# A change to a kernel

A Trainium2 kernel in Tile. Each change is traced through the code before it is run; then its result is given, and at the end why.

## The inputs

From the reference program:

~~~python
kernel_name = 'mk_prb_d2_jaxref_r4_28a8d3'
~~~

The reference program's inputs, by name, type and shape:

~~~text
L0_attn_hidden_states: float32 [4, 512, 512]
L0_attn_position_ids: int32 [4, 512]
L0_attn_q_w: float32 [512, 512]
L0_attn_k_w: float32 [512, 512]
L0_attn_v_w: float32 [512, 512]
L0_attn_o_w: float32 [512, 512]
L0_attn_W1: float32 [32, 16, 16]
L0_attn_b1: float32 [32, 1, 16]
L0_attn_ttt_norm_weight: float32 [32, 16]
L0_attn_ttt_norm_bias: float32 [32, 16]
L0_attn_ttt_lr_weight: float32 [32, 1, 512]
L0_attn_ttt_lr_bias: float32 [32, 1]
L0_attn_learnable_token_idx: float32 [16]
L0_attn_post_norm_weight: float32 [512]
L0_attn_post_norm_bias: float32 [512]
L0_ffn_gate_w: float32 [1408, 512]
L0_ffn_up_w: float32 [1408, 512]
L0_ffn_down_w: float32 [512, 1408]
L0_ffn_gate_s: float32 [1408]
L0_ffn_up_s: float32 [1408]
L0_ffn_down_s: float32 [512]
L1_attn_W_DKV: float32 [512, 128]
L1_attn_b_DKV: float32 [128]
L1_attn_W_UK: float32 [128, 2048]
L1_attn_b_UK: float32 [2048]
L1_attn_W_UV: float32 [128, 2048]
L1_attn_b_UV: float32 [2048]
L1_attn_W_DQ: float32 [512, 384]
L1_attn_b_DQ: float32 [384]
L1_attn_W_UQ: float32 [384, 2048]
L1_attn_b_UQ: float32 [2048]
L1_attn_W_QR: float32 [128, 64]
L1_attn_W_KR: float32 [128, 64]
L1_attn_W_O: float32 [2048, 512]
L1_attn_b_O: float32 [512]
L1_ffn_gate_up_proj: float32 [4, 512, 1024]
L1_ffn_down_proj: float32 [4, 512, 512]
~~~

## The kernel

This version passes the check below. Parts that the changes do not touch are left out, as marked.

~~~python
import math
from contextlib import ExitStack
from itertools import chain
import numpy as np
import concourse.bass as bass
import concourse.tile as tile
from concourse import mybir
from concourse.masks import make_identity
from concourse._compat import with_exitstack
F32 = mybir.dt.float32
AF = mybir.ActivationFunctionType
ALU = mybir.AluOpType
AX = mybir.AxisListType
PSUM = bass.MemoryType.PSUM
P = 128
B, L, HS = 4, 512, 512
NT = B * L
NC = HS // P
NH, HD, K = 32, 16, 16
NM = L // K
NG = 16
W2 = NG * HD
CH = 4
CT = CH * K
NCHUNK = NM // CH
CW = B * CT
# ... lines 27 to 34 stand in the diff
NI = INTER // P
H, D, KVC, QC, RD = 16, 128, 128, 384, 64
HALF = RD // 2
THETA = 10000.0
NHG = 4
HPG = H // NHG
KQ = P - HALF
E, EI = 4, 512
@with_exitstack
def trunk_kernel(ctx: ExitStack, tc: tile.TileContext, a: dict, out: bass.AP):
    nc = tc.nc
    const = ctx.enter_context(tc.tile_pool(name="const", bufs=1))
    def load(pool, name, shape, src=None, eng=None):
        t = pool.tile(shape, F32, tag=name, name=name)
        (eng or nc.sync).dma_start(out=t, in_=a[name] if src is None else src)
        return t
    ident = const.tile([P, P], F32, tag="ident", name="ident")
    make_identity(nc, ident)
    eps_ln = const.tile([P, 1], F32, tag="eps_ln", name="eps_ln")
    nc.vector.memset(eps_ln, LN_EPS)
    dram = ctx.enter_context(tc.tile_pool(name="dram", bufs=1, space=bass.MemoryType.DRAM))
    yd = dram.tile([B, L, HS], F32, tag="yd", name="yd")
    xe_d = dram.tile([2 * NCHUNK, P, NC, E, 32], F32, tag="xe_d", name="xe_d")
    lat_d = dram.tile([1 + QC // P, P, B, NCHUNK, CT], F32, tag="lat_d", name="lat_d")
    bo = const.tile([P, HS], F32, tag="bo", name="bo")
# ... lines 60 to 63 left out
    with ExitStack() as px:
        one = px.enter_context(tc.tile_pool(name="b_one", bufs=1))
        wk = px.enter_context(tc.tile_pool(name="b_wk", bufs=2))
        ps_pj = px.enter_context(tc.tile_pool(name="b_pspj", bufs=2, space=PSUM))
        ps_ff = px.enter_context(tc.tile_pool(name="b_psff", bufs=2, space=PSUM))
        ps_dn = px.enter_context(tc.tile_pool(name="b_psdn", bufs=1, space=PSUM))
        ps_st = px.enter_context(tc.tile_pool(name="b_psst", bufs=1, space=PSUM))
        quarters = [slice(32 * q, 32 * q + 32) for q in range(4)]
        def mm(out, lhsT, rhs, start=True, stop=True):
            nc.tensor.matmul(out, lhsT=lhsT, rhs=rhs, start=start, stop=stop, skip_group_check=True)
        def psum():
            return ps_pj.tile([P, 512], F32, tag="pj", name="pj")
        xTs, xns = {}, {}
        def load_rows(t, src, ch, u):
            for b2 in range(2):
                nc.sync.dma_start(
                    out=t[b2 * CT : (b2 + 1) * CT, :], in_=src[2 * u + b2, ch * CT : (ch + 1) * CT, :]
                )
        def row_norm(dst, src, nm):
            st = wk.tile([P, 6], F32, tag="ln_st", name=f"ln_st{nm}")
            mv = wk.tile([P, 2], F32, tag="ln_mv", name=f"ln_mv{nm}")
            nc.vector.bn_stats(out=st, in_=src)
            nc.vector.bn_aggr(out=mv, in_=st)
            rs = wk.tile([P, 1], F32, tag="ln_rs", name=f"ln_rs{nm}")
            nc.scalar.activation(rs, mv[:, 1:2], AF.Sqrt, bias=eps_ln, scale=1.0)
            nc.vector.reciprocal(rs, rs)
            nc.vector.tensor_scalar(dst, src, mv[:, 0:1], rs, ALU.subtract, ALU.mult)
        def transposed(src):
            pt = psum().rearrange("p (c t) -> p c t", c=NC)
            for c in range(NC):
                nc.tensor.transpose(pt[:, c, :], src[:, c * P : (c + 1) * P], ident)
            return pt
        def norm_rows(ch):
            for u in range(2):
                xt = wk.tile([P, HS], F32, tag="xt", name=f"xt{ch}_{u}", bufs=4)
                load_rows(xt, a["x"], ch, u)
                row_norm(xt, xt, f"{ch}_{u}")
                xns[ch, u] = xt
        def norm_turn(ch):
            xTs[ch] = wk.tile([P, NC, CW], F32, tag="xT", name=f"xT{ch}", bufs=3)
            for u in range(2):
                nc.scalar.copy(xTs[ch][:, :, u * P : (u + 1) * P], transposed(xns.pop((ch, u))))
                yield 0.6
        norm_rows(0)
        wk_w = load(one, "wk", [P, NC, HS], a["wk"].rearrange("(c p) o -> p c o", p=P))
        wvl = one.tile([P, NC, HS + NS * 4], F32, tag="wv", name="wvl")
        wv_w = wvl[:, :, :HS]
# ... lines 111 to 113 left out
        row = {nm: wk.tile([P, HS], F32, tag="yf", name=f"row_{nm}", bufs=4)[:1] for nm in ("gamma", "beta", "dsc", "small")}
        rows_small = row["small"][:, : P + K]
        for name in ("gamma", "beta"):
            nc.scalar.dma_start(
                out=row[name].rearrange("o (be al x) -> o be al x", be=NC, al=4),
                in_=by_head(name).rearrange("al be h d -> be al (h d)").unsqueeze(0),
            )
        nc.scalar.dma_start(out=rows_small[:, :P], in_=a["lrb"].rearrange("p o -> o p"))
        nc.scalar.dma_start(out=rows_small[:, P:], in_=a["tok"].unsqueeze(0))
        bones = load(one, "bones", [P, P], eng=nc.scalar)
        m2 = load(one, "m2", [P, 2], eng=nc.scalar)
        gamma_row = wk.tile([P, HS], F32, tag="xr", name="gamma_row")
        gbeta_row = one.tile([P, HS], F32, tag="gbeta_row", name="gbeta_row")
        lrw = load(one, "lrw", [P, NC, P], a["lrw"].rearrange("(c p) m -> p c m", p=P))
        wq_w = load(one, "wq", [P, NC, HS], a["wq"].rearrange("(c p) o -> p c o", p=P))
        one_row = one.tile([1, P], F32, tag="one_row", name="one_row")
        nc.vector.memset(one_row, 1.0)
        def spread_row(dst, src):
            pr = psum()[:, : src.shape[-1]]
            mm(pr, one_row, src)
# ... lines 134 to 141 left out
        for h in range(2):
            r = slice(4 * h, 4 * h + 4)
# ... lines 144 to 146 left out
            for j, name in enumerate(("gamma", "b1")):
                nc.gpsimd.dma_start(out=tok8[r, j], in_=by_head(name)[:, :, h].rearrange("al be d -> be al d"))
        w0 = one.tile([P, NC, HD], F32, tag="w0", name="w0")
        for al in range(4):
            for h in range(2):
                src = a["W1"].rearrange("p (be bp h d) -> p be bp h d", be=4, bp=2, h=2)
                p0 = 32 * al + 16 * h
                nc.gpsimd.dma_start(out=w0[p0 : p0 + 16], in_=src[32 * al : 32 * al + 16, :, 0, h, :])
# ... lines 155 to 159 left out
        nc.vector.tensor_mul(wv_w, wv_w, gamma_row.unsqueeze(1).to_broadcast([P, NC, HS]))
        nc.vector.tensor_copy(
            wvl[:, :, HS:].rearrange("p c (s al) -> p c s al", s=NS),
# ... lines 163 to 166 left out
        for _ in norm_turn(0):
            pass
        rows_d = [dram.tile([CH, NS, K, B, RW], F32, tag=f"rows{ch}", name=f"rows{ch}") for ch in range(NCHUNK)]
        z_d = [dram.tile([NC * P, B, CT], F32, tag=f"z{ch}", name=f"z{ch}") for ch in range(NCHUNK)]
        k1, q1, rows = {}, {}, {}
        def features(ch, w, got, tag, bufs):
            t = got[ch] = wk.tile([P, NC, CW], F32, tag=tag, name=f"{tag}_{ch}", bufs=bufs)
            for be in range(NC):
                pp = psum()[:, :CW]
                for c in range(NC):
                    mm(pp, w[:, c, be * P : (be + 1) * P], xTs[ch][:, c, :], c == 0, c == NC - 1)
                nc.scalar.copy(t[:, be, :], pp)
                yield 1.72
# ... lines 180 to 183 left out
        def token_tile(ch, u):
            t = wk.tile([P, NS, RW], F32, tag="rows", name=f"rows_{ch}_{u}")
            view = t.rearrange("p (be h) x -> p be h x", h=2)
            tcols = slice(u * P, (u + 1) * P)
            def split(ap):
                return ap.rearrange("p (be al h d) -> p be al h d", be=NC, al=4, h=2)
            pk = psum()
            for be in range(NC):
                nc.tensor.transpose(pk[:, be * P : (be + 1) * P], k1[ch][:, be, tcols], ident)
            for h in range(2):
                nc.scalar.copy(
                    view[:, :, h, 0:64].rearrange("p be (al d) -> p be al d", d=HD), split(pk)[:, :, :, h, :]
                )
            yield 0.6
            half = HS // 2
            for e2, cols in enumerate((slice(0, half), slice(half, HS + NS * 4))):
                n = cols.stop - cols.start
                pv = psum()[:, :n]
                for c in range(NC):
                    mm(pv, xTs[ch][:, c, tcols], wvl[:, c, cols], c == 0, c == NC - 1)
                part = slice(2 * e2, 2 * e2 + 2)
                for h in range(2):
                    nc.vector.tensor_add(
                        view[:, part, h, 64:128].rearrange("p be (al d) -> p be al d", d=HD),
                        pv[:, :half].rearrange("p (be al h d) -> p be al h d", be=2, al=4, h=2)[:, :, :, h, :],
                        split(gbeta_row)[:, part, :, h, :],
                    )
                yield n / 149
            pl = pv[:, half:].rearrange("p (s al) -> p s al", s=NS)
# ... lines 213 to 220 left out
            yield 0.0
        def spread(ap):
            return ap.unsqueeze(2).to_broadcast([P, NG, HD])
        def prepare(n):
# ... lines 225 to 230 left out
            for h in range(2):
                nc.gpsimd.tensor_scalar_mul(sk[:, :, :, h, :], at(k1[ch], slice(0, P)), m2[:, h : h + 1])
            for al, r in enumerate(quarters):
# ... lines 234 to 241 left out
            return dict(
                sk=sk.rearrange("p b be h t -> p (b be) (h t)"), km=km.rearrange("p b al h d -> p (b al) (h d)"), kv=kv
            )
        def weights_out(n):
            flat = wacc.rearrange("p b be d -> p (b be) d")
            for al, r in enumerate(quarters):
                (nc.vector.tensor_copy if al < 2 else nc.scalar.copy)(wq_bd[r, :, al, :HD], flat[r])
# ... lines 249 to 252 left out
        def first_product(n, pre):
            pz = ps_st.tile([P, NG, 2 * HD], F32, tag="pz", name=f"pz_{n}")
            mm(pz[:, :, :HD], bones, gsum.rearrange("p b al d -> p (b al) d"), True, False)
            for b in range(B):
                for be, r in enumerate(quarters):
                    mm(
# ... lines 259 to 265 left out
        def gradient(n, pz, pre):
            z = pz[:, :, :HD]
            s = wk.tile([P, NG], F32, tag="s", name=f"s_{n}")
            nc.vector.tensor_reduce(s, z, AX.X, ALU.add)
            xh = wk.tile([P, NG, HD], F32, tag="xh", name=f"xh_{n}", bufs=1)
            nc.vector.scalar_tensor_tensor(xh, spread(s), -1.0 / HD, z, ALU.mult, ALU.add)
# ... lines 272 to 274 left out
            nc.vector.tensor_reduce(v, sq, AX.X, ALU.add)
            r = wk.tile([P, NG], F32, tag="r", name=f"r_{n}")
            nc.scalar.activation(r, v, AF.Sqrt, bias=eps_ttt, scale=1.0 / HD)
# ... lines 278 to 284 left out
            nc.vector.tensor_mul(
                by_batch(pair[:, 0]),
                by_batch(xh),
                g2.rearrange("p al d -> p (al d)").unsqueeze(1).to_broadcast([P, B, 4 * HD]),
# ... lines 289 to 292 left out
            nc.vector.tensor_reduce(
                s12.rearrange("p k g -> p (k g)"), pair.rearrange("p k g d -> p (k g) d"), AX.X, ALU.add
            )
            u = wk.tile([P, NG, HD], F32, tag="u", name=f"u_{n}", bufs=1)
            nc.vector.scalar_tensor_tensor(u, spread(s12[:, 0, :]), -1.0 / HD, pair[:, 0], ALU.mult, ALU.add)
            nc.vector.tensor_mul(xh, xh, spread(s12[:, 1, :]))
            nc.vector.scalar_tensor_tensor(u, xh, -1.0 / HD, u, ALU.mult, ALU.add)
# ... lines 300 to 302 left out
        def update(n, g, pre):
            for be, r in enumerate(quarters):
                (nc.vector.tensor_copy if be < 2 else nc.scalar.copy)(g_bd[r, :, be, :], g[r])
            for b in range(B):
                for al, r in enumerate(quarters):
                    mm(
# ... lines 309 to 315 left out
            nc.vector.scalar_tensor_tensor(flat, g, ntok, flat, ALU.mult, ALU.add)
        zch, zbs = {}, {}
        def queries_out(n, wh):
            po = ps_st.tile([P, NC, 4, K + 1], F32, tag="pso", name=f"pso_{n}")
            for b, r in enumerate(quarters):
                for be in range(NC):
                    mm(po[r, be, :, :K], wh[:, 4 * b + be, :], wq_bd[:, 4 * b + be, :, HD:], be == 0, False)
            return po
        def out_operands(n, g, pz):
# ... lines 325 to 327 left out
            for be, r in enumerate(quarters):
                nc.vector.scalar_tensor_tensor(
# ... lines 330 to 332 left out
                    mneg[r].unsqueeze(1).to_broadcast([32, NG, K]),
                    ALU.add,
                    ALU.mult,
                )
            return gh
        def emit_out(n, po, gh):
            ch, i = divmod(n, CH)
            for al in range(4):
                for b, r in enumerate(quarters):
                    mm(
# ... lines 343 to 353 left out
            if i == CH - 1:
                dst = z_d[ch].rearrange("(x hd) b t -> hd x b t", hd=32)
                for b, r in enumerate(quarters):
# ... lines 357 to 361 left out
        dsc = one.tile([P, HS], F32, tag="dsc", name="dsc")
        nc.gpsimd.dma_start(out=row["dsc"], in_=a["dsc"].unsqueeze(0))
        hid, yf = {}, {}
        def gate_up(ch, i):
            if i == 0:
                hid[ch] = wk.tile([P, NI, CW], F32, tag="hid", name=f"hid_{ch}", bufs=1)
            pf = ps_ff.tile([P, 2, CW], F32, tag="pf", name=f"pf_{ch}_{i}")
            for j, nm in enumerate(("wg", "wu")):
                w = wk.tile([P, NC, P], F32, tag=nm, name=f"{nm}_{ch}_{i}")
                nc.sync.dma_start(out=w, in_=a[nm][i])
                for c in range(NC):
                    mm(pf[:, j, :], w[:, c, :], xTs[ch][:, c, :], c == 0, c == NC - 1)
            sg = wk.tile([P, CW], F32, tag="sg", name=f"sg_{ch}_{i}")
            nc.scalar.activation(sg, pf[:, 0, :], AF.Silu, scale=gs[:, i : i + 1])
            nc.vector.scalar_tensor_tensor(
                hid[ch][:, i, :], pf[:, 1, :], us[:, i : i + 1], sg, ALU.mult, ALU.mult
            )
            yield 3.43
        def down(ch, u):
            xr = wk.tile([P, HS], F32, tag="xr", name=f"xr_{ch}_{u}")
            load_rows(xr, a["x"], ch, u)
            pd = ps_dn.tile([P, HS], F32, tag="pd", name=f"pd_{ch}_{u}")
            for i in range(NI):
                w = wk.tile([P, HS], F32, tag="wd", name=f"wd_{ch}_{u}_{i}", bufs=4)
                nc.sync.dma_start(out=w, in_=a["wd"][i * P : (i + 1) * P, :])
                mm(pd, hid[ch][:, i, u * P : (u + 1) * P], w, i == 0, i == NI - 1)
                if i in (3, 7):
                    yield 3.43
            t = wk.tile([P, HS], F32, tag="yf", name=f"yf_{ch}_{u}", bufs=4)
# ... lines 391 to 394 left out
            yield 2.57
        ch8 = one.tile([NS, 4, 32], F32, tag="ch8", name="ch8")
        for j, name in enumerate(("gamma", "beta")):
# ... lines 398 to 404 left out
        wo = one.tile([P, NC, HS], F32, tag="wo", name="wo")
        onesd = one.tile([P, P], F32, tag="onesd", name="onesd")
        nc.vector.memset(onesd, 1.0 / HS)
        brow = one.tile([P, HS], F32, tag="brow", name="brow")
        def finish_constants():
            nc.sync.dma_start(out=wo, in_=a["wo"].rearrange("(c p) o -> p c o", p=P))
            spread_row(dsc, row["dsc"])
            pt = psum()[:, :NS]
            nc.tensor.transpose(pt, ch8.rearrange("s al x -> s (al x)"), ident[:NS, :NS])
            nc.vector.tensor_copy(by_ch, pt)
            yield 1.0
            pr = psum()
            for c in range(NC):
                pnb_b = wk.tile([P, P], F32, tag="pnb_b", name=f"pnb_b{c}")
                nc.vector.tensor_copy(pnb_b, pnb[:, c : c + 1].to_broadcast([P, P]))
                mm(pr, pnb_b, wo[:, c, :], c == 0, c == NC - 1)
            nc.vector.tensor_copy(brow, pr)
# ... lines 422 to 450 stand in the diff
            return t[:, 0]
        def finish(ch):
            store = nc.sync if ch + 1 < NCHUNK else nc.scalar
            zb = zbs.pop(ch)
            sq = wk.tile([P, NC, CW], F32, tag="pn_sq", name=f"pn_sq_{ch}", bufs=1)
            nc.scalar.activation(sq, zb, AF.Square)
            for j in range(2):
                half = zb[:, 2 * j : 2 * j + 2].rearrange("p c t -> p (c t)")
                pv = psum()
                mm(pv, bones, sq[:, 2 * j : 2 * j + 2].rearrange("p c t -> p (c t)"))
                rs = wk.tile([P, 512], F32, tag="pn_rs", name=f"pn_rs_{ch}_{j}", bufs=1)
                nc.scalar.activation(rs, pv, AF.Sqrt, bias=eps_ttt, scale=1.0 / HD)
                nc.vector.reciprocal(rs, rs)
                nc.vector.tensor_mul(half, half, rs)
            for be in range(NC):
                nc.scalar.activation(
                    zb[:, be], zb[:, be], AF.Identity, bias=beta_ch[:, be : be + 1], scale=gamma_ch[:, be : be + 1]
                )
            nc.gpsimd.tensor_add(zb, zb, q1[ch])
            yield 1.72
            pm = psum()[:, :CW]
            mm(pm, onesd, over_blocks(sq, zb))
            nc.vector.tensor_sub(zb, zb, pm.unsqueeze(1).to_broadcast([P, NC, CW]))
            nc.scalar.activation(sq, zb, AF.Square)
            over_blocks(sq, sq)
            yield 0.43
            pt = psum()
            rt = wk.tile([P, 2], F32, tag="pn_rt", name=f"pn_rt_{ch}")
            for u in range(2):
                mm(pt[:, u : u + 1], sq[:, 0, u * P : (u + 1) * P], onesd[:, :1])
            nc.scalar.activation(rt, pt[:, :2], AF.Sqrt, bias=eps_ttt, scale=1.0)
            nc.vector.reciprocal(rt, rt)
            for u in range(2):
                po = psum()
                for be in range(NC):
                    mm(po, zb[:, be, u * P : (u + 1) * P], wo[:, be, :], be == 0, be == NC - 1)
                t = yf.pop((ch, u))
                nc.vector.scalar_tensor_tensor(t, po, rt[:, u : u + 1], t, ALU.mult, ALU.add)
# ... lines 489 to 492 left out
                xt = wk.tile([P, HS], F32, tag="xt", name=f"x1_{ch}_{u}", bufs=4)
                row_norm(xt, t, f"1_{ch}_{u}")
                xns[ch, u] = xt
                yield 4.4
            if ch >= NCHUNK - 2:
                t = wk.tile([P, NC, CW], F32, tag="xT", name=f"xl_{ch}", bufs=3)
                part = parts[ch] = t.rearrange("p c w -> p (c w)").rearrange("p (u c e x) -> p u c e x", u=2, c=NC, e=E)
            for u in range(2):
                if ch >= NCHUNK - 2:
                    xs = part[:, u]
                else:
                    xs = wk.tile([P, NC, E, 32], F32, tag="xs", name=f"xs_{ch}_{u}")
                nc.scalar.copy(xs, transposed(xns.pop((ch, u))).rearrange("p c (j e) -> p c e j", e=E))
                store.dma_start(out=xe_d[2 * ch + u], in_=xs)
                yield 0.6
        parts, lw = {}, []
        def latent_operands():
            wd = a["W_DKV"].rearrange("(c p) o -> p c o", p=P)
            lw.append(load(one, "lrw", [P, NC, KVC], wd))
            wd = a["W_DQ"].rearrange("(c p) o -> p c o", p=P)
            for o in (slice(0, 2 * P), slice(2 * P, QC)):
# ... lines 514 to 516 left out
                nc.sync.dma_start(out=t, in_=wd[:, :, o])
                lw.extend(t[:, :, i * P : (i + 1) * P] for i in range(n // P))
        def latent_rows(k):
            t = parts[2 * k, 2 * k + 1] = one.tile([P, 4, NC, E, 32], F32, tag=("wk", "wv", "wq")[k], name=f"xl_{k}")
            for i in range(4):
                nc.sync.dma_start(out=t[:, i], in_=xe_d[4 * k + i])
        def latents(key):
            part = parts.pop(key)
            ks = key if isinstance(key, tuple) else (key,)
            n = len(ks)
            for m, w in enumerate(lw):
                pl = psum()[:, : n * CW]
                for c in range(NC):
                    mm(pl, w[:, c, :], part[:, :, c], c == 0, c == NC - 1)
                st = wk.tile([P, 512], F32, tag="xs", name=f"lat_{ks[0]}_{m}")
# ... lines 532 to 546 stand in the diff
            if ch + 1 == NCHUNK:
                latent_operands()
            for i in range(NI):
                yield from gate_up(ch, i)
                if ch + 1 == NCHUNK and i in (2, 5, 8):
                    latent_rows(i // 3)
                if i == NI - 3:
# ... lines 554 to 560 stand in the diff
                    norm_turn(ch + 1), keys(ch + 1), token_tile(ch + 1, 0), token_tile(ch + 1, 1), queries(ch + 1)
                )
            else:
                yield from fin
            for u in range(2):
                dn = down(ch, u)
                for j in range(3):
# ... lines 568 to 574 stand in the diff
            if ch + 2 < NCHUNK:
                norm_rows(ch + 2)
            if ch + 1 == NCHUNK:
                for key in sorted(parts, key=str):
                    yield from latents(key)
        def take(it, k):
            for _ in range(k):
                v = next(it, None)
                if v is not None:
                    yield v
        done = {0}
        work = chain(*(between(ch) for ch in range(NCHUNK)))
        due = 0.0
        def fill(us):
            nonlocal due
            due += us
            while due > 0 and (v := next(work, None)) is not None:
                due -= v
        norm_rows(1)
        for _ in chain(keys(0), token_tile(0, 0), token_tile(0, 1), queries(0)):
            pass
        nc.vector.tensor_add(tok, tok, tinv)
        nc.vector.tensor_scalar(tok, tok, 0.0, 1.0 / HD, ALU.max, ALU.mult)
# ... lines 598 to 604 left out
        pt = psum()[:, :P]
        mm(pt, sel8, tok8.rearrange("s j al d -> s (j al d)"))
        nc.vector.tensor_copy(by_tok.rearrange("p j al d -> p (j al d)"), pt)
        g2, b0 = by_tok[:, 0], by_tok[:, 1]
        nc.vector.tensor_mul(g2, g2, g2)
        def centre(t):
            s = one.tile([P, 4], F32, tag="cen", name="cen")
            nc.vector.tensor_reduce(s, t, AX.X, ALU.add)
            nc.vector.scalar_tensor_tensor(
                t, s.unsqueeze(2).to_broadcast([P, 4, HD]), -1.0 / HD, t, ALU.mult, ALU.add
            )
        centre(w0)
        centre(b0)
        wacc = ps_st.tile([P, B, NC, HD], F32, tag="wacc", name="wacc")
        mm(wacc, ident, w0.unsqueeze(1).to_broadcast([P, B, NC, HD]))
        gsum = one.tile([P, B, 4, HD], F32, tag="gsum", name="gsum")
        nc.vector.tensor_scalar_mul(gsum, b0.unsqueeze(1).to_broadcast([P, B, 4, HD]), 1.0 / HD)
        def zeroed(name, shape):
            t = one.tile(shape, F32, tag=name, name=name)
# ... lines 624 to 628 left out
        for be, r in enumerate(quarters):
            nc.vector.tensor_copy(a_bd[r, :, be, K : K + 1], ntok[r].unsqueeze(1).to_broadcast([32, NG, 1]))
# ... lines 631 to 638 left out
        for h in range(2):
            nc.vector.tensor_scalar(b0h[:, :, h, :], b0, m2[:, h : h + 1], 1.0 / HD, ALU.mult, ALU.mult)
        pb = psum()
        for b in range(B):
            for al in range(4):
                mm(
                    pb[quarters[b], :NG].rearrange("p (be al) -> p be al", be=4)[:, :, al],
# ... lines 646 to 648 left out
        nc.vector.tensor_copy(bias_o, pb[:, :NG])
        fill(START)
        pre = prepare(0)
        for n in range(NM):
# ... lines 653 to 657 left out
            gaps = GAPS if n // CH + 1 < NCHUNK else LAST_GAPS
            fill(gaps[0])
            update(n, g, pre)
            fill(gaps[1])
            emit_out(n, po, gh)
            fill(gaps[2])
            if n + 1 < NM:
                while (n + 1) // CH not in done:
                    fill(1.0)
                pre = prepare(n + 1)
        fin = finish(NCHUNK - 1)
# ... lines 669 to 675 stand in the diff
    lat = ctx.enter_context(tc.tile_pool(name="lat", bufs=1, reuse_waits="tile"))
    ckv = lat.tile([P, B, L], F32, tag="ckv", name="ckv")
    cq = lat.tile([P, QC // P, B, L], F32, tag="cq", name="cq")
    scale = 1.0 / math.sqrt(D)
    trig_k = lat.tile([P, L], F32, tag="trig_k", name="trig_k")
    trig_q = lat.tile([P, L], F32, tag="trig_q", name="trig_q")
    wqr = lat.tile([P, RD], F32, tag="W_QR", name="W_QR")
    wkr = lat.tile([P, RD], F32, tag="W_KR", name="W_KR")
# ... lines 684 to 694 stand in the diff
            tc.keep_in_program_order(nc.sync.dma_start(**kw))
        def gates(e):
            gu = gate_w[e] if e < 2 else (wg, one)[e % 2].tile([P, NC, 2 * EI], F32, tag=f"gu{e % 2}", name=f"gu_{e}")
            fetch(out=gu, in_=a["gu"][e].rearrange("(c p) o -> p c o", p=P))
            return gu
        def downs(e):
            dn = wk.tile([P, EI // P, HS], F32, tag="dn", name=f"dn_{e}")
            fetch(out=dn, in_=a["dn"][e].rearrange("(c p) o -> p c o", p=P))
            return dn
        gu = gate_w[0]
        nc.gpsimd.dma_start(out=gu, in_=a["gu"][0].rearrange("(c p) o -> p c o", p=P))
        xe = wg.tile([P, 2 * NCHUNK, NC, E, 32], F32, tag="xe", name="xe")
        for k in range(2 * NCHUNK):
            if k < 2 * NCHUNK - 2:
# ... lines 709 to 711 left out
        ws = {0: (gu, downs(0))}
# ... lines 713 to 716 left out
                )
        def by_chunk(ap):
            return ap.rearrange("p (k b j) -> p k b j", k=NCHUNK, b=B)
        def by_batch(ap):
            return ap.rearrange("p b (k j) -> p k b j", k=NCHUNK)
        for b in range(B):
            fetch(out=y[b], in_=rows_of(yd, b))
        for e in range(E):
            gu, dn = ws.pop(e)
            if e + 1 < E:
                ws[e + 1] = gates(e + 1), downs(e + 1)
# ... lines 728 to 733 stand in the diff
                    nc.sync.dma_start(
                        out=trig_k[RD:, :].rearrange("p (k e j) -> p k e j", k=NCHUNK, e=E)[:, :, k],
                        in_=a["trig"][:, k * P : (k + 1) * P].rearrange("p (k j) -> p k j", k=NCHUNK),
                    )
                nc.sync.dma_start(out=ckv, in_=lat_d[0].rearrange("p b k x -> p b (k x)"))
                for i in range(QC // P):
# ... lines 740 to 748 stand in the diff
                nc.vector.tensor_mul(
                    by_batch(inter[:, i].rearrange("p (b j) -> p b j", b=B)), by_chunk(pu), by_chunk(sg)
                )
            for b in range(B):
                po = psp.tile([P, HS], F32, tag="po", name=f"epo_{e}_{b}")
                for i in range(EI // P):
                    nc.tensor.matmul(
                        po,
                        lhsT=inter[:, i, b * P : (b + 1) * P],
                        rhs=dn[:, i, :],
                        start=(i == 0),
# ... lines 760 to 771 stand in the diff
                for b in range(B):
                    pt = psp.tile([P, E, P], F32, tag="pa", name=f"lv_tr_{b}")
                    for k in range(E):
                        nc.tensor.transpose(pt[:, k, :], ckv[:, b, k * P : (k + 1) * P], ident)
                    nc.scalar.copy(lv[:, b], pt)
    with ExitStack() as px:
# ... lines 778 to 817 stand in the diff
            nc.vector.scalar_tensor_tensor(
                t1[RD:mid, :], ps[RD:mid, :], bias[RD:mid, :], trig[RD:mid, :], ALU.add, ALU.mult
            )
            t2 = wk.tile([P, L], F32, tag="t2", name=f"t2_{nm}")
            nc.vector.scalar_tensor_tensor(
                t2[RD:mid, :], ps[mid:, :], bias[mid:, :], trig[mid:, :], ALU.add, ALU.mult
            )
            nc.gpsimd.tensor_sub(t[RD:mid, :], t1[RD:mid, :], t2[RD:mid, :])
        def queries_keys(hg, b, h, w):
            nm = f"{hg}_{b}_{h}"
            hh = hg * HPG + h
            kT = wk.tile([P, L], F32, tag="kT", name=f"kT_{nm}")
            pk = ps_pj.tile([P, L], F32, tag="pj", name=f"pk_{nm}")
            nc.tensor.matmul(pk, lhsT=w["uk"][:, h, :], rhs=ckv[:, b, :], start=True, stop=True)
            nc.scalar.activation(kT[:RD, :], pk[:RD, :], AF.Identity, bias=buk[:RD, hh : hh + 1], scale=1.0)
            rotate(kT, pk, buk[:, hh : hh + 1], trig_k, f"k{nm}")
            qT = wk.tile([P, L], F32, tag="qT", name=f"qT_{nm}")
            pq = ps_pj.tile([P, L], F32, tag="pj", name=f"pq_{nm}")
# ... lines 836 to 842 stand in the diff
            return qT, kT
        def probabilities(qT, kT, i, nm):
            ps = ps_sc.tile([P, L], F32, tag="sc", name=f"sc_{nm}_{i}")
            nc.tensor.matmul(ps, lhsT=qT[:KQ, i * P : (i + 1) * P], rhs=kT[:KQ, :], start=True, stop=True)
            mx = wk.tile([P, 1], F32, tag="mx", name=f"mx_{nm}_{i}", bufs=4)
            nc.vector.tensor_reduce(mx, ps, AX.X, ALU.max, negate=True)
            sm = wk.tile([P, 1], F32, tag="sm", name=f"sm_{nm}_{i}", bufs=4)
            pr = wk.tile([P, L], F32, tag="pr", name=f"prob_{nm}_{i}", bufs=4)
            nc.scalar.activation(pr, ps, AF.Exp, bias=mx, scale=1.0, accum_out=sm)
            nc.vector.reciprocal(sm, sm)
            nc.scalar.mul(pr, pr, sm)
            return pr
        def softmax(qT, kT, nm):
            tt = wk.tile([P, L // 32, 2, E, K], F32, tag="tt", name=f"tt_{nm}")
            for i in range(E):
                pr = probabilities(qT, kT, i, nm)
# ... lines 859 to 862 left out
        def turned_at_once(prs, nm):
            prT = wk.tile([P, E, 8, E, K], F32, tag="prT", name=f"prT_{nm}", bufs=3)
            for i, pr in enumerate(prs):
                pt = ps_sc.tile([P, E, P], F32, tag="sc", name=f"tr_{nm}_{i}")
                for k in range(E):
                    tc.keep_in_program_order(nc.tensor.transpose(pt[:, k, :], pr[:, k * P : (k + 1) * P], ident))
                (nc.vector.tensor_copy if i % 2 else nc.scalar.copy)(
                    prT[:, :, :, i, :], pt.rearrange("p k (x j) -> p k x j", j=K)
                )
            return prT.rearrange("p k x i j -> p k (x i j)")
        def turn(tt, nm):
            prT = wk.tile([P, E, E, P], F32, tag="prT", name=f"prT_{nm}", bufs=3)
            src = tt.rearrange("p (k kq) e i j -> p k kq (e i j)", kq=4)
            for qb in range(4):
                for kq in range(4):
                    nc.sync.dma_start(
                        out=prT[32 * kq : 32 * kq + 32, :, qb, :], in_=src[32 * qb : 32 * qb + 32, :, kq, :]
                    )
            return prT.rearrange("p k qb x -> p k (qb x)")
        def context(prT, b, ctxT, h, nm, pool=ps_pj, tag="pj"):
            pc = pool.tile([P, L], F32, tag=tag, name=f"pc_{nm}")
# ... lines 884 to 889 left out
            nc.scalar.copy(
# ... lines 891 to 893 left out
        def project_out(hg, b, w, ctxT, heads, po):
            for e in range(E):
                if heads[0] == 0:
                    po[e] = ps_pj.tile([P, HS], F32, tag="pj", name=f"po_{hg}_{b}_{e}")
                for h in heads:
                    ins = nc.tensor.matmul(
                        po[e],
                        lhsT=ctxT[:, h, e * P : (e + 1) * P],
                        rhs=w["vo"][:, h, :],
                        start=(h == 0),
                        stop=(h == HPG - 1),
                    )
                    if len(heads) < HPG:
                        tc.keep_in_program_order(ins)
                if heads[-1] == HPG - 1:
                    nc.vector.tensor_add(y[b][:, e, :], po.pop(e), y[b][:, e, :])
                    if hg == NHG - 1:
# ... lines 911 to 923 stand in the diff
                last = [probabilities(*qk[i - 1], k, f"{i - 1}") for k in range(E)]
            elif 0 <= i - 1 < len(units):
                probs[i - 1] = turn(softmax(*qk.pop(i - 1), f"{i - 1}"), f"{i - 1}")
            if i >= 3:
                hg, b, h = units[i - 3]
# ... lines 929 to 934 stand in the diff
        context(probs.pop(len(units) - 2), B - 1, at[1], HPG - 2, "next", ps_sc, "sc")
        prT = turned_at_once(last, "last")
        project_out(NHG - 1, B - 1, *at, range(HPG - 2, HPG - 1), po)
        context(prT, B - 1, at[1], HPG - 1, "last", ps_sc, "sc")
        project_out(NHG - 1, B - 1, *at, range(HPG - 1, HPG), po)
def _constants():
    p = np.arange(P)
    b2, t = (p // 16) % 2, p % 16
    i = np.arange(K)
    same = b2[:, None] == np.arange(2)[None, :]
    causal = t[:, None] <= i[None, :]
    inv_freq = np.float32(1.0) / np.float32(THETA) ** (np.arange(0, RD, 2, dtype=np.float32) / np.float32(RD))
# ... lines 947 to 955 left out
def _layout(inp):
    p = np.arange(P)
    q, r16 = p // 32, p % 16
    hg, bp, h2 = np.meshgrid(np.arange(4), np.arange(2), np.arange(2), indexing="ij")
    head = hg.reshape(-1)[None, :] * 8 + q[:, None] * 2 + h2.reshape(-1)[None, :]
# ... lines 961 to 966 left out
    perm = np.concatenate([np.arange(RD, D), np.arange(RD)])
    cols = (np.arange(H)[:, None] * D + perm[None, :]).reshape(-1)
# ... lines 969 to 972 left out
    return {
# ... lines 974 to 989 left out
        "wd": inp["L0_ffn_down_w"].T,
# ... lines 991 to 995 left out
        "W_UK": inp["L1_attn_W_UK"][:, cols],
        "b_UK": by_part(inp["L1_attn_b_UK"][cols]),
        "W_UV": inp["L1_attn_W_UV"],
        "b_UV": inp["L1_attn_b_UV"],
        "W_DQ": inp["L1_attn_W_DQ"],
        "b_DQ": by_part(inp["L1_attn_b_DQ"]),
        "W_UQ": inp["L1_attn_W_UQ"][:, cols],
# ... lines 1003 to 1005 left out
        "W_O": inp["L1_attn_W_O"],
        "b_O": inp["L1_attn_b_O"],
# ... lines 1008 to 1010 left out
def kernel(**inputs):
    import concourse.bacc as _bacc
    from concourse.bass_utils import run_bass_kernel_spmd as _run
# ... lines 1014 to 1016 left out
    for name, v in {**_layout(given), **_constants()}.items():
        v = np.ascontiguousarray(v)
        arrays[f"in_{name}"] = v
        args[name] = nc.dram_tensor(f"in_{name}", v.shape, mybir.dt.from_np(v.dtype), kind="ExternalInput").ap()
    out = nc.dram_tensor("out_0", (B, L, HS), F32, kind="ExternalOutput").ap()
# ... lines 1022 to 1025 left out
~~~

## The check

Each version is built for the chip and then run in the instruction-level simulator with its race detector on. The run must end, and the outputs must be finite and agree with the reference within bounds. A version can fail by a data race, a semaphore race, a deadlock, NaN or inf, wrong values, a read of memory that it has not written, or a refusal by the build. The simulator fills memory that was never written with NaN and refuses most reads of bytes that still belong to an earlier tile. Tile gives a tile its slot at its first write; tiles of one tag take their slots in the order in which the code first writes them, while other ready work may be reordered; a deadlock over slots is found when the kernel is built.

## Change 1, to the kernel above

~~~diff
--- before.py
+++ after.py
@@ -27,8 +27,8 @@
 NS = 8
 RW = 2 * 64 + 4
 START = 20.0
-GAPS, LAST_GAPS = (11.0, 4.0, 8.0), (10.0, 4.0, 5.0)
-LAST_FINISH = (9.0, 17.0, 5.0)
+GAPS, LAST_GAPS = (11.0, 3.0, 8.0), (10.0, 3.0, 7.0)
+LAST_FINISH = (10.0, 14.0, 7.0, 0.0, 3.0, 1.0)
 TTT_EPS = 1e-6
 LN_EPS = 1e-5
 INTER = 1408
@@ -422,29 +422,6 @@
             for c in range(NC):
                 nc.vector.tensor_scalar_mul(wo[:, c, :], wo[:, c, :], pnw[:, c : c + 1])
             yield 3.43
-        ones32 = one.tile([P, P], F32, tag="ones32", name="ones32")
-        nc.vector.memset(ones32, 1.0 / 32)
-        buv16 = one.tile([H, D], F32, tag="buv16", name="buv16")
-        nc.gpsimd.dma_start(out=buv16, in_=a["b_UV"].rearrange("(h d) -> h d", d=D))
-        buv_b = one.tile([P, H, 32], F32, tag="buv_b", name="buv_b")
-        nc.gpsimd.dma_start(out=bo, in_=a["b_O"].unsqueeze(0).to_broadcast([P, HS]))
-        def value_bias(hg):
-            if hg == 0:
-                pt = psum()[:, :H]
-                nc.tensor.transpose(pt, buv16, ident[:H, :H])
-                nc.vector.tensor_copy(buv_b, pt.unsqueeze(2).to_broadcast([P, H, 32]))
-            pb = psum()
-            for h, r in enumerate(quarters):
-                w = wk.tile([P, HS], F32, tag="wd", name=f"wob_{hg}_{h}", bufs=4)
-                nc.sync.dma_start(out=w, in_=a["W_O"][(4 * hg + h) * D : (4 * hg + h + 1) * D, :])
-                mm(pb[r], buv_b[:, 4 * hg + h, :], w)
-            part = wk.tile([P, HS], F32, tag="xt", name=f"bo_part{hg}", bufs=4)
-            nc.vector.tensor_copy(part, pb)
-            yield 1.3
-            pb = psum()
-            mm(pb, ones32, part)
-            nc.vector.tensor_add(bo, pb, bo)
-            yield 0.86
         def over_blocks(t, z):
             nc.vector.tensor_add(t[:, :2], z[:, :2], z[:, 2:])
             nc.vector.tensor_add(t[:, 0], t[:, 0], t[:, 1])
@@ -532,15 +509,18 @@
                 view = pl.rearrange("p (k u e b j) -> p k u e b j", k=n, u=2, e=E, b=2)
                 to = st[:, : n * CW].rearrange("p (b k e j) -> p b k e j", b=B, k=n, e=E)
                 for b in range(B):
-                    nc.scalar.activation(
-                        to[:, b], view[:, :, b // 2, :, b % 2], AF.Identity, bias=lat_b[:, m : m + 1], scale=1.0
-                    )
+                    part_b = view[:, :, b // 2, :, b % 2]
+                    if m % 2:
+                        nc.vector.tensor_scalar(to[:, b], part_b, lat_b[:, m : m + 1], None, ALU.add)
+                    else:
+                        nc.scalar.activation(to[:, b], part_b, AF.Identity, bias=lat_b[:, m : m + 1], scale=1.0)
                 nc.scalar.dma_start(
                     out=lat_d[m][:, :, ks[0] : ks[0] + n], in_=to.rearrange("p b k e j -> p b k (e j)")
                 )
                 yield 1.72 * n
         lat_b = one.tile([P, 1 + QC // P], F32, tag="lat_b", name="lat_b")
         nc.gpsimd.dma_start(out=lat_b[:, :1], in_=a["b_DKV"])
+        nc.gpsimd.dma_start(out=bo, in_=a["b_O"].unsqueeze(0).to_broadcast([P, HS]))
         nc.gpsimd.dma_start(out=lat_b[:, 1:], in_=a["b_DQ"])
         def between(ch):
             fin = finish(ch - 1) if ch > 0 else iter(())
@@ -554,7 +534,6 @@
                     yield from take(fin, 1)
             if ch == 0:
                 yield from finish_constants()
-            extra = value_bias(ch - 1) if 1 <= ch <= NHG else iter(())
             nxt = iter(())
             if ch + 1 < NCHUNK:
                 nxt = chain(
@@ -568,7 +547,6 @@
                     yield from take(nxt, 2)
                     yield from take(dn, 1)
                     yield from take(fin, 1)
-            yield from extra
             yield from nxt
             done.add(ch + 1)
             yield from fin
@@ -669,7 +647,7 @@
         for us in LAST_FINISH:
             fill(us)
             next(fin)
-        for _ in chain(work, fin, latents(NCHUNK - 1)):
+        for _ in chain(latents(NCHUNK - 1), work):
             pass
     ypool = ctx.enter_context(tc.tile_pool(name="ypool", bufs=1, reuse_waits="tile"))
     y = [ypool.tile([P, E, HS], F32, tag=f"y{b}", name=f"y{b}") for b in range(B)]
@@ -684,11 +662,74 @@
     buk = lat.tile([P, H], F32, tag="b_UK", name="b_UK")
     buq = lat.tile([P, H], F32, tag="b_UQ", name="b_UQ")
     lv = lat.tile([P, B, E, KVC], F32, tag="lv", name="lv")
+    quarters = [slice(32 * q, 32 * q + 32) for q in range(4)]
+    buv = lat.tile([P, H], F32, tag="b_UV", name="b_UV")
+    bo_part = lat.tile([P, HS], F32, tag="bo_part", name="bo_part")
+    ones = lat.tile([P, P], F32, tag="ones", name="ones")
+    nc.gpsimd.memset(ones, 1.0)
+    ups = ["uk"] + [f"uq{i}" for i in range(QC // P)]
+    def group_tiles(pool, hg):
+        w = {nm: pool.tile([P, HPG, D], F32, tag=nm, name=f"{nm}_{hg}", bufs=1) for nm in ups}
+        w["vo"] = pool.tile([P, HPG, HS], F32, tag="vo", name=f"vo_{hg}", bufs=1)
+        return w
+    def fold(w, hg, wk, psum, bufs):
+        c = slice(hg * HPG * D, (hg + 1) * HPG * D)
+        srcs = [a["W_UK"][:, c]] + [a["W_UQ"][i * P : (i + 1) * P, c] for i in range(QC // P)]
+        for nm, src in zip(ups, srcs):
+            nc.sync.dma_start(out=w[nm][:, :, :RD], in_=src.rearrange("p (h d) -> p h d", h=HPG)[:, :, :RD])
+        srcs.append(a["W_UV"][:, c])
+        raws, turned, ows = {}, {}, {}
+        def output_rows(h):
+            ows[h] = wk.tile([P, HS], F32, tag="ow", name=f"ow_{hg}_{h}", bufs=2)
+            nc.sync.dma_start(out=ows[h], in_=a["W_O"][(hg * HPG + h) * D : (hg * HPG + h + 1) * D, :])
+        n = len(srcs)
+        for i in range(n + 2):
+            if 0 <= i - 2 < n - 1:
+                wt, wr, to = turned.pop(i - 2), wkr if i == 2 else wqr, w[ups[i - 2]]
+                pw = psum(f"pw_{hg}_{i}").rearrange("p (h d) -> p h d", h=HPG)[:, :, :RD]
+                for h in range(HPG):
+                    nc.tensor.matmul(pw[:, h, :], lhsT=wt[:, h, :], rhs=wr, start=True, stop=True)
+                nc.scalar.copy(to[:, :, RD:], pw)
+            if 0 <= i - 1 < n:
+                t = turned[i - 1] = wk.tile([P, HPG, P], F32, tag="wt", name=f"wt_{hg}_{i - 1}", bufs=bufs)
+                nc.vector.transpose(
+                    out=t.rearrange("p h c -> p (h c)"), in_=raws.pop(i - 1).rearrange("p h c -> p (h c)")
+                )
+            if i < n:
+                raw = raws[i] = wk.tile([P, HPG, P], F32, tag="raw", name=f"raw_{hg}_{i}", bufs=bufs)
+                view = srcs[i].rearrange("(cq r) (h dq d) -> dq r h cq d", r=32, h=HPG, dq=4)
+                for dq, r in enumerate(quarters):
+                    for h in range(HPG):
+                        nc.sync.dma_start(
+                            out=raw[r, h].rearrange("r (cq d) -> r cq d", cq=4), in_=view[dq, :, h]
+                        )
+            if i >= n:
+                output_rows(i - n)
+            yield
+        wt = turned.pop(n - 1)
+        for h in range(HPG):
+            pv = psum(f"pvo_{hg}_{h}")
+            nc.tensor.matmul(pv, lhsT=wt[:, h, :], rhs=ows[h], start=True, stop=True)
+            nc.scalar.copy(w["vo"][:, h, :], pv)
+            hh = hg * HPG + h
+            if hh == 0:
+                nc.vector.tensor_scalar_mul(bo_part, ows[h], buv[:, :1])
+            else:
+                nc.vector.scalar_tensor_tensor(bo_part, ows[h], buv[:, hh : hh + 1], bo_part, ALU.mult, ALU.add)
+            if h + 2 < HPG:
+                output_rows(h + 2)
+            if h == 1:
+                yield
+        if hg == NHG - 1:
+            pb = psum("pbo")
+            nc.tensor.matmul(pb, lhsT=ones, rhs=bo_part, start=True, stop=True)
+            nc.vector.tensor_add(bo, pb, bo)
     with ExitStack() as px:
         one = px.enter_context(tc.tile_pool(name="d_one", bufs=1, reuse_waits="tile"))
         wk = px.enter_context(tc.tile_pool(name="d_wk", bufs=2, reuse_waits="tile"))
         wg = px.enter_context(tc.tile_pool(name="d_wg", bufs=1, reuse_waits="tile"))
         psp = px.enter_context(tc.tile_pool(name="d_ps", bufs=2, space=PSUM))
+        ps_gu = px.enter_context(tc.tile_pool(name="d_psgu", bufs=2, space=PSUM))
         gate_w = [one.tile([P, NC, 2 * EI], F32, tag="gu1", name="gu_1")]
         gate_w.insert(0, wg.tile([P, NC, 2 * EI], F32, tag="gu0", name="gu_0"))
         def fetch(**kw):
@@ -728,6 +769,10 @@
             if e == 1:
                 nc.sync.dma_start(out=wqr, in_=a["W_QR"])
                 nc.sync.dma_start(out=wkr, in_=a["W_KR"])
+                buv16 = wk.tile([H, D], F32, tag="buv16", name="buv16", bufs=1)
+                nc.sync.dma_start(out=buv16, in_=a["b_UV"].rearrange("(h d) -> h d", d=D))
+                w0 = group_tiles(lat, 0)
+                first = fold(w0, 0, wk, lambda nm: psp.tile([P, 512], F32, tag="pa", name=nm), 1)
                 nc.sync.dma_start(out=buk, in_=a["b_UK"])
                 nc.sync.dma_start(out=buq, in_=a["b_UQ"])
                 for k in range(E):
@@ -740,9 +785,11 @@
                     nc.sync.dma_start(out=cq[:, i], in_=lat_d[1 + i].rearrange("p b k x -> p b (k x)"))
             inter = wk.tile([P, EI // P, B * P], F32, tag="inter", name=f"inter_{e}")
             for i in range(EI // P):
-                pg = psp.tile([P, B * P], F32, tag="pg", name=f"epg_{e}_{i}")
+                if e > 1:
+                    next(first, None)
+                pg = ps_gu.tile([P, B * P], F32, tag="pg", name=f"epg_{e}_{i}")
                 product(e, pg, gu, i * P)
-                pu = psp.tile([P, B * P], F32, tag="pu", name=f"epu_{e}_{i}")
+                pu = ps_gu.tile([P, B * P], F32, tag="pu", name=f"epu_{e}_{i}")
                 product(e, pu, gu, EI + i * P)
                 sg = wk.tile([P, B * P], F32, tag="sg", name=f"esg_{e}_{i}")
                 nc.scalar.activation(sg, pg, AF.Silu)
@@ -760,12 +807,16 @@
                         stop=(i == EI // P - 1),
                     )
                 nc.vector.tensor_add(y[b][:, e, :], po, y[b][:, e, :])
-                nc.gpsimd.tensor_add(y[b][:, e, :], y[b][:, e, :], bo)
+            if e in (1, 2):
+                next(first, None)
             if e == 1:
                 for wr, bias in ((wkr, buk), (wqr, buq)):
                     pb = psp.tile([P, 512], F32, tag="pa", name="pb")
                     nc.tensor.matmul(pb[RD:, :H], lhsT=wr, rhs=bias, start=True, stop=True)
                     nc.vector.tensor_copy(bias[RD:, :], pb[RD:, :H])
+                pb = psp.tile([P, 512], F32, tag="pa", name="pbuv")
+                nc.tensor.transpose(pb[:, :H], buv16, ident[:H, :H])
+                nc.vector.tensor_copy(buv, pb[:, :H])
                 nc.vector.tensor_scalar_mul(buq[:RD, :], buq[:RD, :], scale)
                 nc.vector.tensor_scalar_mul(trig_q[RD:, :], trig_k[RD:, :], scale)
             if e == 2:
@@ -778,40 +829,6 @@
         wk = px.enter_context(tc.tile_pool(name="e_wk", bufs=2, reuse_waits="tile"))
         ps_pj = px.enter_context(tc.tile_pool(name="e_pspj", bufs=4, space=PSUM))
         ps_sc = px.enter_context(tc.tile_pool(name="e_pssc", bufs=4, space=PSUM))
-        def turned(w, nm):
-            pt = ps_pj.tile([P, HPG, P], F32, tag="pj", name=f"ptw_{nm}")
-            for h in range(HPG):
-                nc.tensor.transpose(pt[:, h, :], w[:, h, :], ident)
-            t = wk.tile([P, HPG, P], F32, tag="wt", name=f"wt_{nm}")
-            nc.scalar.copy(t, pt)
-            return t
-        def group_weights(hg):
-            c = slice(hg * HPG * D, (hg + 1) * HPG * D)
-            def loaded(name, src, bufs=2):
-                t = wk.tile([P, HPG, src.shape[-1] // HPG], F32, tag=name, name=f"{name}_{hg}", bufs=bufs)
-                nc.sync.dma_start(out=t, in_=src.rearrange("p (h d) -> p h d", h=HPG))
-                return t
-            def fold(w, wr, nm):
-                wt = turned(w, f"{nm}_{hg}")
-                pw = ps_pj.tile([P, HPG, RD], F32, tag="pj", name=f"pw_{nm}_{hg}")
-                for h in range(HPG):
-                    nc.tensor.matmul(pw[:, h, :], lhsT=wt[:, h, :], rhs=wr, start=True, stop=True)
-                nc.scalar.copy(w[:, :, RD:], pw)
-            uk = loaded("uk", a["W_UK"][:, c])
-            uq = [loaded(f"uq{i}", a["W_UQ"][i * P : (i + 1) * P, c]) for i in range(QC // P)]
-            uv = loaded("uv", a["W_UV"][:, c], bufs=1)
-            ow = wk.tile([P, HPG, HS], F32, tag="ow", name=f"ow_{hg}", bufs=1)
-            nc.sync.dma_start(out=ow, in_=a["W_O"][c, :].rearrange("(h p) o -> p h o", p=P))
-            fold(uk, wkr, "uk")
-            for i in range(QC // P):
-                fold(uq[i], wqr, f"uq{i}")
-            uvt = turned(uv, f"uv_{hg}")
-            vo = wk.tile([P, HPG, HS], F32, tag="vo", name=f"vo_{hg}")
-            for h in range(HPG):
-                pv = ps_pj.tile([P, HS], F32, tag="pj", name=f"pvo_{hg}_{h}")
-                nc.tensor.matmul(pv, lhsT=uvt[:, h, :], rhs=ow[:, h, :], start=True, stop=True)
-                nc.scalar.copy(vo[:, h, :], pv)
-            return dict(uk=uk, uq=uq, vo=vo)
         def rotate(t, ps, bias, trig, nm):
             mid = RD + HALF
             t1 = wk.tile([P, L], F32, tag="t1", name=f"t1_{nm}")
@@ -836,7 +853,7 @@
             nq = QC // P
             for i in range(nq):
                 nc.tensor.matmul(
-                    pq, lhsT=w["uq"][i][:, h, :], rhs=cq[:, i, b, :], start=(i == 0), stop=(i == nq - 1)
+                    pq, lhsT=w[f"uq{i}"][:, h, :], rhs=cq[:, i, b, :], start=(i == 0), stop=(i == nq - 1)
                 )
             nc.scalar.activation(qT[:RD, :], pq[:RD, :], AF.Identity, bias=buq[:RD, hh : hh + 1], scale=scale)
             rotate(qT, pq, buq[:, hh : hh + 1], trig_q, f"q{nm}")
@@ -911,13 +928,17 @@
                         nc.sync.dma_start(out=rows_of(out, b)[:, e], in_=y[b][:, e])
         units = [(hg, b, h) for hg in range(NHG) for b in range(B) for h in range(HPG)]
         ws, cs, qk, probs = {}, {}, {}, {}
-        ws[0] = group_weights(0)
+        folds = iter(())
+        ws[0] = w0
         for i in range(len(units) + 1):
             if i < len(units):
                 hg, b, h = units[i]
                 if h == 0:
                     if b == 1 and hg + 1 < NHG:
-                        ws[hg + 1] = group_weights(hg + 1)
+                        ws[hg + 1] = group_tiles((lat, wk)[(hg + 1) % 2], hg + 1)
+                        folds = fold(
+                            ws[hg + 1], hg + 1, wk, lambda nm: ps_pj.tile([P, 512], F32, tag="pj", name=nm), 2
+                        )
                     cs[hg, b] = wk.tile([P, HPG, L], F32, tag="ctxT", name=f"ctxT_{hg}_{b}")
                 qk[i] = queries_keys(hg, b, h, ws[hg])
             if i == len(units):
@@ -929,6 +950,11 @@
                 context(probs.pop(i - 3), b, cs[hg, b], h, f"{i - 3}")
                 if h == HPG - 1:
                     project_out(hg, b, ws[hg], cs[hg, b], range(HPG), {})
+            if i % HPG != 0:
+                next(folds, None)
+            if 0 <= i - len(units) + HPG * B < HPG * B:
+                b, e = divmod(i - len(units) + HPG * B, HPG)
+                nc.gpsimd.tensor_add(y[b][:, e, :], y[b][:, e, :], bo)
         at = ws[NHG - 1], cs[NHG - 1, B - 1]
         po = {}
         project_out(NHG - 1, B - 1, *at, range(HPG - 2), po)
~~~

### Trace

1. The diff in order.
 - Constants: `GAPS`, `LAST_GAPS` and a six-entry `LAST_FINISH`.
 - `value_bias` is removed with `ones32`, `buv16`, `buv_b` and its uses of tags `wd`, `xt` and `pj`.
 - `latents`: odd `m` moves to VectorE (PSUM to tag `xs`).
 - The `bo` load moves; `extra` goes.
 - The drain becomes `chain(latents(NCHUNK - 1), work)`.
 - New `lat` tiles `buv`, `bo_part`, `ones`; new `group_tiles` and `fold`.
 - Pool `ps_gu` takes `pg` and `pu`.
 - At e=1, `buv16`, `w0` and `first` appear; `next(first)` calls follow.
 - The `bo` add moves to the attention loop; `turned` and `group_weights` go; `uq` keys change; `folds` is stepped per unit.

2. `finish` yields 1.72, 0.43, 4.4, 4.4, 0.6, 0.6, six in all. Six `next(fin)` calls stop at the sixth yield, after the last `store.dma_start`. Nothing follows that yield, so dropping `fin` from the drain loses no instruction, and no StopIteration arises.

3. Can `for key in sorted(parts, key=str)` see key 7, making a second `parts.pop(7)` raise? `parts[7]` is set during the fifth `next(fin)`. Before that line, between(7) yields 11×3.43=37.7 for gate_up, about 12.2 for finish(6) and 18.9 for the downs: 68.8. The last chunk gives 4×20=80 from a point where 7 is already in `done`, then 10+14+7+0+3=34 more. At 114 against 68.8 plus a small remainder, the list is built well before key 7 exists. Key 7 is then popped only by the explicit call. `yf.pop((7, 0))` in the third `next` comes at 111, also past the downs.

4. `latents(7)` now runs while another `latents` generator may be suspended. Its `yield` follows the store, so no `pl` or `st` is left half written in Python order. `xl_7` takes the fourth slot request after xT6 in a three-slot tag; its predecessor xT6 is last read in chunk 6. No cycle forms.

5. The VectorE form reads one PSUM tensor and an SBUF `[P,1]` scalar, and writes fp32 SBUF with three free dims (k, e, j=16). The Trainium skill's PSUM page permits VectorE one PSUM tensor input. Each `m` has its own `pl` tile, so ScalarE and VectorE do not share a live bank.

6. Removed `value_bias`: it was the writer that added to `bo`. Now `bo` gets `b_O` by DMA, still in the first phase, and one add at the end of group 3's fold. `ones32`, `buv_b` and the old `buv16` have no remaining readers in printed lines.

7. `fold` arithmetic. `raw[32dq+r, h, 32cq+d] = W[32cq+r, 128h+32dq+d]`. The VectorE transpose works on independent 32×32 blocks, so `wt[32dq+d, h, 32cq+r]` holds that value: the full per-head transpose, W[c, d] at [d, c]. The sixteen DMAs cover all four quarters, four heads and 128 columns. The product with `wkr` for index 0 and `wqr` for 1 to 3 fills `[:, :, RD:]`; the sync DMAs fill `:RD`. Both halves are written.

8. The fold loop, n=5, i=0..6. At i=2, wt0 is read before wt1 is written; raw1 is turned before raw2 loads. At i=5, wt3 is read and then wt4 (W_UV) written. At i=6 only `output_rows(1)` runs. With bufs=1 each new tile follows its predecessor's last reader. `ow` has two slots: row 2 follows head 0's matmul and `bo_part` read, row 3 follows head 1's. No slot deadlock.

9. Step count: seven loop yields, one at h==1, so nine `next` calls finish it. Group 0: one at the end of e=1, four in e=2, one at its end, and the third call in e=3 is the ninth. `buv` is written at e=1, before its first read in the eighth. `wqr` and `wkr` are loaded before `fold` starts.

10. Groups 1 to 3: group 1 is created at i=4 and stepped at 5,6,7,9,10,11,13,14,15, nine calls, just before its use at i=16. Group 2 is created at i=20 and reuses w0's `lat` slots; w0's last reader is project_out at i=18. Group 3 is created at i=36 and reuses group 1's `wk` slots, last read at i=34. No write precedes a needed old reader.

11. `bo` is finished at i=47. The adds run at i=48..63, b=0 at 48..51. project_out(3,0), which stores `y[0]`, comes at i=54; b=1 adds end at 55 against 58, b=2 at 59 against 62, b=3 at 63 before the tail. Every `y[b][:, e, :]` receives the bias once, before its store.

12. The bias value: `bo_part` sums `W_O` rows times `buv[:, hh]` over 16 heads, beginning with a plain multiply at hh==0. A ones matmul sums the partitions and broadcasts. The former 1/32 factor undid the 32-fold repeat in `buv_b`, so the two agree.

13. PSUM. Expert phase: `psp` has `po` and `pa`, two each; `ps_gu` has `pg` and `pu`, two each: 8 banks. Attention: 4+4, with fold tiles in the existing `pj` tag and none live across a yield. `pw` packs four single matmuls in a bank. Each `start` clears written-bits but not data, per the Trainium skill's PSUM page, and nothing accumulates there, so earlier heads' columns survive.

14. SBUF, expert phase, bytes per partition. Printed const 512+32+2048=2592; `y` 32768. `lat`: ckv 8192, cq 24576, trig 4096, wqr/wkr 512, buk/buq 128, lv 8192, buv 64, bo_part 2048, ones 512, uk/uq 8192, vo 8192: 64704. gu1 16384; gu0 plus xe 49152. `wk`: dn 16384, inter 16384, sg 4096, buv16 512, raw 2048, wt 2048, ow 4096: 45568. Total 211168 of about 208 KiB, about 1,660 spare. Const lines 60 to 63 are left out, so the margin is not fully known.

15. SBUF, attention: const, `y` and `lat` 100064. `wk`: group 16384, kT/qT 8192, tt 16384, prT 24576, pr 8192, t1/t2 8192, mx/sm 256, ctxT 16384, raw/wt/ow 12288: 110848. Total 210912, also inside.

16. Names: `quarters` is rebound to equal values; `w0` is rebound after `centre(w0)` and `mm(wacc, ...)` are done; `fold` takes `wk` and `psum` as parameters. `w[f"uq{i}"]` matches `ups`. GpSimd touches only SBUF in `ones`, `y` and `bo`.

17. Weighing. No ordering, value or slot fault emerges. The residual risk is the space total, which printed lines fit by under 2 KiB. The riskiest new access is group 2's DMA into w0's slots, closed by creation at i=20 after `project_out` at i=18. The forecast is that the version passes.

Verdict before the run: it passes the check (chance of passing: 83 in 100).

### Result

The version passed the check. It also gave the right result on a Trainium2 chip.

## Why change 1 passed

A near version read memory that it had not written, or went out of bounds:

~~~text
RuntimeError: Attempt to read data for sbuf tensor bo_70 (id: 8) accessed memory that's uninitialized
~~~

From that version to this one:

~~~diff
--- before.py
+++ after.py
@@ -521,4 +521,5 @@
         lat_b = one.tile([P, 1 + QC // P], F32, tag="lat_b", name="lat_b")
         nc.gpsimd.dma_start(out=lat_b[:, :1], in_=a["b_DKV"])
+        nc.gpsimd.dma_start(out=bo, in_=a["b_O"].unsqueeze(0).to_broadcast([P, HS]))
         nc.gpsimd.dma_start(out=lat_b[:, 1:], in_=a["b_DQ"])
         def between(ch):
~~~

The removed block held `bo`'s load beside `value_bias`. Apart from the re-added load, no later line of the new version initialises `bo`: `fold` builds `bo_part`, and at `hg == NHG - 1` runs `nc.vector.tensor_add(bo, pb, bo)`, which reads `bo` as its second input before overwriting it. The GpSimd adds into `y` read it only afterwards. The line that keeps this right is the re-added `nc.gpsimd.dma_start(out=bo, in_=a["b_O"].unsqueeze(0).to_broadcast([P, HS]))`. It fills all 128 partitions and 512 columns with the output bias, and Tile orders the add behind it.

The near version differs by that line alone and stops on uninitialised `bo_70`. The message names the tensor but not the reader; likely it is that `tensor_add`, the first printed read. The stop also shows that no left-out line writes the whole of `bo` before that read. The rule, from the code and the message: an accumulation that reads its own output needs an earlier write.

The other open places hold by count: the nine `next(folds, None)` calls for the last group end at i=47, and the bias adds start at i=48.

The trace in hindsight. The forecast was right. Step 6 decided it: it saw `value_bias` removed, then found the DMA of `b_O` that writes `bo` ahead of the last fold's add. Step 11 puts the end of that add at i=47 and the adds of `bo` into `y` after it.

One false count, in step 4: "takes the fourth slot request after xT6". The later requests are xT7, `xl_6` and `xl_7`, so it is the third, which is why three slots make xT6 the predecessor; the conclusion stands.

Steps 14 and 15 recount to 211168 and 210912 bytes, but rested on the left-out const lines 60 to 63. The passing build settles that doubt about space.

To carry over. When a change deletes a block that held a tile's initialising load, and the new code still accumulates into that tile with an op that reads its own output, check that a write to the whole tile remains before the first such op.
